# A change to a kernel

A Trainium2 kernel in raw Bass. Each change is traced through the code before it is run; then its result is given, and at the end why.

## The inputs

From the reference program:

~~~python
kernel_name = 'mk_conv_preact_d4_conv_nchw16_r4_758e38'
~~~

The reference program's inputs, by name, type and shape:

~~~text
x: float32 [8, 16, 128, 128]
L0_conv_weights: float32 [16, 16, 3, 3]
L0_conv_biases: float32 [16]
L2_conv_weight: float32 [16, 16, 3, 3]
L3_conv_K: float32 [3, 3, 16, 16]
~~~

## The kernel

This version passes the check below. Parts that the changes do not touch are left out, as marked.

~~~python
import concourse.bass as bass
import numpy as np
from concourse import mybir
from contextlib import ExitStack
B, C, H, W = 8, 16, 128, 128
G = 8
GC = C // G
EPS = 1e-5
TAPS = 3
WIN = 8
OUT_ROWS = WIN - TAPS + 1
NBLK = -(-H // OUT_ROWS)
LAST_ROW = H + 1 - WIN
OP = OUT_ROWS * C
FULL = (NBLK - 1) * OUT_ROWS
SPLIT_G = [(0, 4), (4, 4), (8, 4), (12, 4), (16, 4), (20, 2)]
NG = len(SPLIT_G)
# ... lines 18 to 61 left out
def at(per, b, n=0):
    return b * per + n
def wait(eng, sem, value):
    if isinstance(value, int) and value <= 0:
        return
    eng.wait_ge(sem, value)
# ... lines 68 to 71 left out
def build(nc, x, w0, b0, w2, w3, consts, y, rows_dram):
    x1_dram = nc.dram_tensor("x1_dram", (B, H, C, W), mybir.dt.float32, kind="Internal").ap()
    f32, f32r = mybir.dt.float32, mybir.dt.float32r
    ALU, ACT, AX = mybir.AluOpType, mybir.ActivationFunctionType, mybir.AxisListType
    ctx = ExitStack()
    with ctx:
# ... lines 78 to 81 left out
        def sem(name):
            return ctx.enter_context(nc.semaphore(name))
# ... lines 84 to 103 left out
        class Conv:
            def __init__(self, name, weights, stat, d=None):
# ... lines 106 to 118 left out
                self.s_win = sem(f"win_{name}_loaded")
                self.s_stat = sem(f"stat_{name}_ready")
# ... lines 121 to 123 left out
                self.s_fix = sem(f"win_{name}_fixed")
                self.s_w = sem(f"w_{name}_ready")
                self.s_dh = sem(f"dh_{name}_ready")
                self.s_dl = sem(f"dl_{name}_ready")
                self.s_acc = sem(f"acc_{name}_ready")
                self.s_out = sem(f"out_{name}_ready")
                self.s_chain = sem(f"chain_{name}")
        class Lodger:
            def __init__(self, name, own, win, d, out, w):
                self.name, self.base, self.stat = name, own.base, own.stat
                self.win, self.d, self.out, self.w, self.scaled = win.win, d.d, out.out, w.w, w.scaled
                self.col = sb(f"col_{name}", [128, 16])
                self.mv = sb(f"mv_{name}", [128, 2, 2])
                self.bn = sb(f"bn_{name}", [128, NBLK // 3 + 1, 6])
                self.s_win = own.s_win
                self.s_stat, self.s_sum, self.s_ve, self.s_sd = own.s_stat, own.s_sum, own.s_ve, own.s_sd
                self.s_fix, self.s_w, self.s_dh, self.s_dl = own.s_fix, own.s_w, own.s_dh, own.s_dl
                self.s_acc, self.s_out, self.s_chain = own.s_acc, own.s_out, own.s_chain
# ... lines 142 to 147 stand in the diff
        x2 = sb("x2", [H, C, W])
        DN = sb("DN", [H, C, W])
        DS = sb("DS", [H, C, W])
# ... lines 151 to 155 left out
        tC = sb("tC", [128, 6, G])
        pick = sb("pick", [128, 2, G])
# ... lines 158 to 173 left out
        s_x1st = sem("x1_stored")
        s_x1_pool = sem("x1_rows_0_loaded_by_pool")
        sB_bn, sB_sum, sB_ve, sB_sd = (sem(f"rows_B_{n}") for n in ("stat", "sum", "var", "sqrt"))
        sC_bn, sC_sum, sC_ve, sC_sd = (sem(f"rows_C_{n}") for n in ("stat", "sum", "var", "sqrt"))
# ... lines 178 to 194 left out
        s_x2 = sem("x2_ready")
        s_ycol = sem("y_column_ready")
        s_y = sem("y_stored")
# ... lines 198 to 203 stand in the diff
        ON_SP, ON_ACT, ON_POOL = 0, 1, 2
# ... lines 205 to 213 stand in the diff
        n_y = OUT_ROWS + 1
        n_x1st = NG + 1
        n_xd = WIN + 2
        def is_int(b, n):
            return isinstance(b, int) and b == n
# ... lines 219 to 233 stand in the diff
            elif c is cA2 or c is cA and is_int(b, 3):
                eng.wait_ge(cA.s_acc, NG * (b - 1))
            elif not (c is cA0 or c is cA and is_int(b, 1)):
                wait(eng, c.s_acc, at(NG, b))
# ... lines 238 to 242 left out
        def load_x_rows(sp, b):
            win = A_of(b).win
            sp.wait_ge(cA.s_dl, NG * (b - 1) if is_int(b, 2) or is_int(b, 3) else at(NG, b))
            done = s_x_2 if is_int(b, 2) else cA.s_win
            for r in range(WIN):
                sp.dma_start(win[C * r:C * (r + 1), 1:NBLK - 1, :],
                             by_row(x, b, window_row(1) + r, NBLK - 2)).then_inc(done, 16)
            for k in (0, NBLK - 1):
                h0 = window_row(k)
                lo, hi = max(h0, 0), min(h0 + WIN, H)
                sp.dma_start(win[(lo - h0) * C:(hi - h0) * C, k, :],
                             x[bass.ds(b, 1), :, lo:hi, :].rearrange("b c h w -> (b h) c w")).then_inc(done, 16)
        def load_x(eng, b, queue):
            win = A_of(b).win
            eng.wait_ge(s_zero, b + 1)
            for g in range(NG):
                k0, kn = SPLIT_G[g]
                for k in range(k0, k0 + kn):
                    if k % 3 == queue:
                        h0 = window_row(k)
                        lo, hi = max(h0, 0), min(h0 + WIN, H)
                        eng.dma_start(win[(lo - h0) * C:(hi - h0) * C, k, :],
                                      x[bass.ds(b, 1), :, lo:hi, :].rearrange("b c h w -> (b h) c w"))\
                            .then_inc((s_x01p if queue == ON_POOL else s_x01)[b][g], 16)
        def rows_from_windows(eng, g, queue):
            eng.wait_ge(cA.s_out, g + 1)
            k0, kn = SPLIT_G[g]
            out = cA0.out
            for k in range(k0, k0 + kn):
                if k % 3 == queue and k < NBLK - 1:
                    eng.dma_start(x1[OUT_ROWS * k:OUT_ROWS * (k + 1), :, :], out[:, k, :])\
                        .then_inc(s_x1_pool if queue == ON_POOL else s_x1, 16)
                elif k % 3 == queue:
                    first_row = FULL - (LAST_ROW + 1)
                    eng.dma_start(x1[FULL:H, :, :], out[first_row * C:OP, k, :]).then_inc(s_x1, 16)
        def store_x1(sp, b, g):
            sp.wait_ge(cA.s_out, at(NG, b, g + 1))
            k0, kn = SPLIT_G[g]
# ... lines 281 to 286 left out
            if g == NG - 1:
                first = FULL - (LAST_ROW + 1)
                sp.dma_start(x1_dram[bass.ds(b, 1), FULL:H, :, :].rearrange("b h c w -> (b h c) w"),
                             out[first * C:OP, NBLK - 1, :]).then_inc(s_x1st, 16)
        def load_x1(sp, b):
# ... lines 292 to 294 left out
            sp.wait_ge(s_x1st, at(16 * n_x1st, b))
# ... lines 296 to 306 left out
        def store_x2(sp, b, ch):
            sp.wait_ge(s_x2, at(NCHK, b, ch + 1))
            cs = slice(NMAT * ch, NMAT * (ch + 1))
            sp.dma_start(rows_dram[1:H + 1, cs, :], x2[:, cs, :]).then_inc(s_xs, 16)
        def store_x2_edges(sp, b):
            sp.wait_ge(s_x2, at(NCHK, b, NCHK))
            sp.dma_start(rows_dram[0:1, :, :], x2[H - 1:H, :, :]).then_inc(s_xs, 16)
            sp.dma_start(rows_dram[H + 1:H + 2, :, :], x2[0:1, :, :]).then_inc(s_xs, 16)
        def load_x2(sp, b, g):
            if g == 0:
                wait(sp, cC.s_dl, at(NG, b))
                if is_int(b, 0):
                    sp.wait_ge(cA.s_dl, 3 * NG)
                sp.wait_ge(s_xs, at(16 * n_xs, b, 16 * n_xs))
            k0, kn = SPLIT_G[g]
# ... lines 322 to 325 left out
            sp.dma_start(cC.win[:, k0:k0 + regular, :], windows(OUT_ROWS * k0, regular)).then_inc(cC.s_win, 16)
            if regular < kn:
                sp.dma_start(cC.win[:, NBLK - 1:NBLK, :], windows(LAST_ROW + 1, 1)).then_inc(cC.s_win, 16)
        def windows_from_windows(sp, b):
            sp.wait_ge(cC.s_out, at(NG, b, NG))
            wait(sp, cD.s_dl, at(NG, b))
            o, w, last = cC.out, cD.win, NBLK - 1
            above = window_row(last) - OUT_ROWS * (last - 1)
            below = OUT_ROWS * last - (LAST_ROW + 1)
            sp.dma_start(w[C:C + OP, :, :], o[:, :, :]).then_inc(cD.s_win, 16)
            sp.dma_start(w[0:C, 1:last, :], o[OP - C:OP, 0:last - 1, :]).then_inc(cD.s_win, 16)
            sp.dma_start(w[0:C, last, :], o[above * C:(above + 1) * C, last - 1, :]).then_inc(cD.s_win, 16)
            sp.dma_start(w[(WIN - 1) * C:, 0:last - 1, :], o[0:C, 1:last, :]).then_inc(cD.s_win, 16)
            sp.dma_start(w[(WIN - 1) * C:, last - 1, :], o[below * C:(below + 1) * C, last, :])\
                .then_inc(cD.s_win, 16)
# ... lines 341 to 348 stand in the diff
                a0, a1 = max(k0, 1), min(k1, last)
                sp.dma_start(w[0:C, a0:a1, :], o[OP - C:OP, a0 - 1:a1 - 1, :]).then_inc(s, 16)
                b1 = min(k1, last - 1)
                sp.dma_start(w[(WIN - 1) * C:, k0:b1, :], o[0:C, k0 + 1:b1 + 1, :]).then_inc(s, 16)
            above = window_row(last) - OUT_ROWS * (last - 1)
            below = OUT_ROWS * last - (LAST_ROW + 1)
            sp.dma_start(w[0:C, last, :], o[above * C:(above + 1) * C, last - 1, :]).then_inc(s_tail[-1], 16)
            sp.dma_start(w[(WIN - 1) * C:, last - 1, :], o[below * C:(below + 1) * C, last, :])\
                .then_inc(s_tail[-1], 16)
# ... lines 358 to 364 stand in the diff
            for r in range(OUT_ROWS):
# ... lines 366 to 384 stand in the diff
            if nxt:
                load_x1(sp, i + 1)
            if is_int(i, 1):
                store_x1(sp, 3, 3)
            if has_C:
# ... lines 390 to 398 left out
            if is_int(i, 0):
                for g in range(4):
                    store_x1(sp, 2, g)
            store_x2(sp, i, 0)
            store_x2(sp, i, 1)
# ... lines 404 to 410 stand in the diff
                store_x1(sp, i + 3, 0)
                store_x1(sp, i + 3, 1)
            if has_A and not is_int(i, 0):
# ... lines 414 to 432 left out
        class Chain:
            def __init__(self, eng, s, per, b, done=0):
                self.eng, self.s, self.per, self.b, self.n = eng, s, per, b, done
            def __call__(self, ins):
                self.n += 1
                ins.then_inc(self.s, 1)
                self.eng.wait_ge(self.s, at(self.per, self.b, self.n))
        MEAN, NEG, VE, SD, T1, T2, INV, OUTB, DEV, ADD, SPARE, PART, SUM = 0, 1, 2, 3, 4, 5, 6, 7, 8, 10, 12, 13, 14
        def col(c, j, n=1, rows=128):
            return c.col[0:rows, j:j + n]
# ... lines 443 to 448 left out
        def shares(dve, link, c, b, main, last):
            rows, j = (OP, 2) if is_D(c) else (128, 0)
            link(dve.tensor_tensor(col(c, PART, rows=rows), last, share[0:rows, j + 1:j + 2], ALU.mult))
            dve.scalar_tensor_tensor(col(c, SUM, rows=rows), main, share[0:rows, j:j + 1],
                                     col(c, PART, rows=rows), ALU.mult, ALU.add).then_inc(c.s_stat, 1)
        def win_stats_1(dve, c, b, *parts):
            last = NBLK // 3
            rows, src = (OP, C_of(b).out) if is_D(c) else (128, c.win)
            per = SPLIT_G[0][1]
            for part in parts:
                if c is cA2 and part == 0:
                    dve.wait_ge(s_x_2, 16 * n_xd)
                elif c is cA and not is_int(b, 1) and part == 0:
                    dve.wait_ge(cA.s_win, at(16 * n_xd, b, -2 * 16 * n_xd))
                for j in (range(3), range(3, 6), range(6, last))[part]:
                    if is_D(c):
                        dve.wait_ge(cC.s_out, at(NG, b, (3 * j + 2) // per + 1))
                    elif is_int(b, 0) or is_int(b, 1):
                        for g in range(3 * j // per, (3 * j + 2) // per + 1):
                            dve.wait_ge(s_x01[b][g], 16 * (SPLIT_G[g][1] - on_pool(*SPLIT_G[g])))
                            dve.wait_ge(s_x01p[b][g], 16 * on_pool(*SPLIT_G[g]))
                    dve.bn_stats(c.bn[0:rows, j, :], src[:, 3 * j:3 * j + 3, :])
                if part == 2:
                    link = Chain(dve, c.s_chain, NWIN, b)
                    link(dve.bn_stats(c.bn[0:rows, last, :], src[:, NBLK - 1, :]))
                    dve.memset(col(c, SPARE), 0.0)
                    dve.bn_aggr(c.mv[0:rows, 0, :], c.bn[0:rows, 0:last, :])
                    link(dve.bn_aggr(c.mv[0:rows, 1, :], c.bn[0:rows, last, :]))
                    shares(dve, link, c, b, c.mv[0:rows, 0, 0:1], c.mv[0:rows, 1, 0:1])
                    assert link.n == NWIN_1
        def win_stats_2(dve, c, b):
            link = Chain(dve, c.s_chain, NWIN, b, NWIN_1)
            rows = OP if is_D(c) else 128
# ... lines 482 to 492 left out
            elif is_D(c):
                dve.wait_ge(cD.s_win, at(16 * n_x3, b, 16 * n_x3))
            first = dve.tensor_scalar(c.win[:, 0, :], c.win[:, 0, :], edge_keep[:, 0:1], col(c, ADD),
                                      ALU.mult, ALU.add)
            if is_tail(c, b):
                first.then_inc(s_first, 1)
# ... lines 499 to 502 left out
            if is_tail(c, b):
                dve.wait_ge(s_first, 1)
                dve.memset(col(c, SPARE), 0.0).then_inc(c.s_fix, 1)
            else:
                last_window(dve, c).then_inc(c.s_fix, 1)
            assert link.n == NWIN_1 + NWIN_2
        def last_window(dve, c):
            return dve.tensor_scalar(c.win[:, NBLK - 1, :], c.win[:, NBLK - 1, :], edge_keep[:, 1:2],
                                     col(c, ADD + 1), ALU.mult, ALU.add)
        def win_stats_3(dve, c, b):
            dve.wait_ge(c.s_sum, at(2, b, 2))
            dve.tensor_scalar(col(c, VE), misc_ps[:, c.stat + 1:c.stat + 2], EPS, None, ALU.add)\
                .then_inc(c.s_ve, 1)
        def win_stats_4(dve, c, b):
            link = Chain(dve, c.s_chain, NWIN, b, NWIN_1 + NWIN_2)
            dve.wait_ge(c.s_sd, at(1, b, 1))
            newton(dve, link, col(c, INV), col(c, VE), col(c, SD), col(c, T1), col(c, T2))
# ... lines 520 to 526 stand in the diff
                .then_inc(c.s_w, 1)
        def low_parts(dve, c, b, g):
            k0, kn = SPLIT_G[g]
            dve.wait_ge(c.s_dh, at(NG, b, g + 1))
            dve.scalar_tensor_tensor(c.d[:, 1, k0:k0 + kn, 1:W + 1], c.win[:, k0:k0 + kn, :], col(c, MEAN),
                                     c.d[:, 0, k0:k0 + kn, 1:W + 1].bitcast(f32),
                                     ALU.subtract, ALU.subtract).then_inc(c.s_dl, 1)
        def low_parts_pool(pool, c, b, g):
            k0, kn = SPLIT_G[g]
            pool.wait_ge(c.s_dh, at(NG, b, g + 1))
            pool.tensor_tensor(c.d[:, 1, k0:k0 + kn, 1:W + 1], c.win[:, k0:k0 + kn, :],
                               c.d[:, 0, k0:k0 + kn, 1:W + 1].bitcast(f32), ALU.subtract).then_inc(c.s_dl, 1)
        def high_parts(act, c, b, g):
            k0, kn = SPLIT_G[g]
            if is_D(c):
                if isinstance(b, int) and b + 4 >= B:
                    act.wait_ge(cA.s_acc, NG * B)
                else:
                    act.wait_ge(cA.s_acc, at(NG, b + 4, g + 1))
            if is_tail(c, b) and g == 2:
                act.wait_ge(s_tail[1], 16 * n_tail[1])
            if is_tail(c, b) and g == 4:
                act.wait_ge(s_tail[2], 16 * n_tail[2])
            if is_tail(c, b) and g == 5:
# ... lines 551 to 561 stand in the diff
                ins = act.activation(c.win[:, k0:k0 + kn, :], c.win[:, k0:k0 + kn, :], ACT.Identity,
                                     bias=col(c, NEG))
            ins.then_inc(c.s_dh, 1)
        def win_mean(pe, c, b):
            rows = OP if is_D(c) else 128
            pe.wait_ge(c.s_stat, at(2, b, 1))
            pe.matmul(misc_ps[:, c.stat:c.stat + 1], same_group[0:rows, :], col(c, SUM, rows=rows),
                      start=True, stop=True).then_inc(c.s_sum, 1)
        def win_var(pe, c, b):
            rows = OP if is_D(c) else 128
            pe.wait_ge(c.s_stat, at(2, b, 2))
            pe.matmul(misc_ps[:, c.stat + 1:c.stat + 2], same_group[0:rows, :], col(c, SUM, rows=rows),
                      start=True, stop=True).then_inc(c.s_sum, 1)
# ... lines 575 to 580 left out
        def row_stats_2(dve, link, st, dev, s_bn, s_sum, at_col, t, b):
# ... lines 582 to 592 left out
            dve.tensor_tensor(sq, sq, halves[:, :, 2], ALU.add).then_inc(s_bn, 1)
        def row_stats_3(dve, link, s_sum, s_ve, at_col, t, b):
# ... lines 595 to 598 left out
            dve.tensor_scalar(t[:, 2, :], t[:, 4, :], EPS, None, ALU.add).then_inc(s_ve, 1)
# ... lines 600 to 615 left out
        def row_mean_C(pe, b):
            row_mean(pe, stC, sC_bn, sC_sum, M_ROWC, b)
        def row_var_C(pe, b):
            row_var(pe, devC, sC_bn, sC_sum, M_ROWC, b)
        def conv_before(c, b):
# ... lines 621 to 627 stand in the diff
            if g == 0:
                pe.wait_ge(c.s_w, at(1, b, 1))
            pe.wait_ge(c.s_dl, at(NG, b, g + 1))
            if is_C(c):
                pe.wait_ge(s_pad, at(NG, b, g + 1))
            if g >= 2:
                pe.wait_ge(c.s_out, at(NG, b, g - 1))
            elif conv_before(c, b) is not None:
                other, image = conv_before(c, b)
                pe.wait_ge(other.s_out, at(NG, image, NG - 1 + g))
            n = 0
            for dx in range(TAPS):
                for wp, dp in ((0, 0), (0, 1), (1, 0)):
                    ins = pe.matmul(conv_ps[g % 2][0:OP, 0:kn, :], c.w[:, wp, dx * OP:(dx + 1) * OP],
                                    c.d[:, dp, k0:k0 + kn, dx:dx + W], start=n == 0, stop=n == 8)
                    n += 1
            ins.then_inc(c.s_acc, 1)
        def conv_out(act, c, b, g):
            k0, kn = SPLIT_G[g]
            act.wait_ge(c.s_acc, at(NG, b, g + 1))
            if g == 0:
                if c is cA2:
                    act.wait_ge(s_x1, x1_moved(1))
                    act.wait_ge(s_x1_pool, 16 * n_x1_pool)
                elif c is cA and not is_int(b, 1):
# ... lines 653 to 659 stand in the diff
                if c is cD:
                    wait(act, s_y, at(16 * n_y, b))
            wn = W - 1 if is_D(c) else W
            act.activation(c.out[:, k0:k0 + kn, 0:wn], conv_ps[g % 2][0:OP, 0:kn, 0:wn], ACT.Identity,
                           bias=col(c, OUTB, rows=OP)).then_inc(c.s_out, 1)
        def copy_column(pool, out, in_):
            p, *n = out.shape
            ones = ones_all[0:p, 0:int(np.prod(n))]
            if len(n) == 3:
                ones = ones.rearrange("p (a k o) -> p a k o", a=n[0], o=1)
            else:
                ones = ones.unsqueeze(2)
# ... lines 672 to 679 stand in the diff
            return SEGS * r + j + 1
        per_z = SEGS * ROUNDS
        per_zh = (STEPS - 1) * ROUNDS
        KEEP_Q = (3, 4, 5, 6, 7, 8)
        def groups_at(part, *slots, first=0):
            return {q: (part, first + n) for n, q in enumerate(slots)}
        D_SLOTS, C_SLOTS, A_SLOTS = (1, 2, 3, 5, 6, 7), (9, 10, 11, 13, 14, 15), (17, 18, 19, 21, 22, 23)
        FILL = {
            "start": {**groups_at("A2", 4, 6, 8, 10, 12, 14), **groups_at("A", 17, 19, 21, 23)},
# ... lines 689 to 697 stand in the diff
        def filler(i, q):
            part, g = FILL[kind_of(i)].get(q, (None, None))
            if part is None:
                return None
            b = {"D": i - 2, "C": i - 1, "A": i + 3, "A2": 2, "A3": 3}[part]
            return {"D": cD, "C": cC, "A": cA, "A2": cA2, "A3": cA}[part], b, g
        def pe_slot(pe, b, q):
            s, r, j = place(q)
            ch = 2 * r + s
            if j == 0:
                pe.wait_ge(s_DS, at(NCHK, b, ch + 1))
                wait(pe, s_x2, at(NCHK, b, ch - 1 if r else s - 1))
# ... lines 710 to 732 left out
        def pe_norm_T(pe, b, ch, out=None):
            pe.wait_ge(s_DN, at(NCHK, b, ch + 1))
            if out is None:
                out = spare_ps
                wait(pe, s_Ta, at(NCHK, b, ch))
# ... lines 738 to 752 left out
        def pe_cycle(pe, i, has_D, has_C, has_A, nxt, load):
            for q in range(SLOTS):
# ... lines 755 to 771 left out
                if has_A and q == 14:
                    win_var(pe, cA, i + 3)
                if nxt and q == 16:
                    pe_norm_T(pe, i + 1, 3)
                if nxt and q == 19:
# ... lines 777 to 802 stand in the diff
        def win_sqrt(act, c, b):
            act_sqrt(act, c.s_ve, c.s_sd, col(c, SD), col(c, VE), b)
# ... lines 805 to 816 left out
        def act_cycle(act, i, has_D, has_C, has_A, nxt, load):
            for q in range(SLOTS):
# ... lines 819 to 828 left out
                if is_int(i, 0) and q == 2:
                    win_sqrt(act, cA2, 2)
                if is_int(i, 0) and q in (1, 2, 3, 5, 7, 9):
                    high_parts(act, cA2, 2, (1, 2, 3, 5, 7, 9).index(q))
                if has_A and q == 14:
# ... lines 834 to 865 stand in the diff
        def dve_slot(dve, b, q):
            s, r, j = place(q)
            if j < STEPS - 1:
                dve.wait_ge(s_zh[s], at(per_zh, b, (STEPS - 1) * r + j + 1))
                dve.scalar_tensor_tensor(zl[s][:, :, :], z[s][:, :, :], ROOT[j], zh[s][:, :, :].bitcast(f32),
                                         ALU.mult, ALU.subtract).then_inc(s_zl[s], 1)
# ... lines 872 to 903 left out
        def dve_x2_scale(dve, b):
            if not is_int(b, 0):
                dve.wait_ge(s_x2, at(NCHK, b))
            dve.wait_ge(s_chainB, at(NROW_B, b, NROW_B))
            dve.tensor_scalar(sx[:, :], tB[:, 4, :], -float(2 ** STEPS), None, ALU.mult)
        def dve_rows_C_mean(dve, b):
# ... lines 910 to 925 stand in the diff
            row_stats_2(dve, link, stB, devB, sB_bn, sB_sum, M_ROWB, tB, b)
            return link
# ... lines 928 to 933 left out
        def stationary(dve, c, dy):
# ... lines 935 to 937 left out
            dve.tensor_tensor(
# ... lines 939 to 941 left out
                ALU.mult).then_inc(s_toep, 1)
            dve.wait_ge(s_toep, n)
            if dy:
                dve.tensor_tensor(base, base, tmp, ALU.add).then_inc(s_toep, 1)
                dve.wait_ge(s_toep, n + 1)
        def dve_cycle(dve, i, has_D, has_C, has_A, nxt, load):
            for q in range(SLOTS):
# ... lines 949 to 1007 left out
                if has_A and q == 15:
                    win_stats_4(dve, cA, i + 3)
                    win_weights(dve, cA, i + 3)
                if nxt and q == 17:
                    dve_abs(dve, i + 1, 3)
# ... lines 1013 to 1034 stand in the diff
                    dve.wait_ge(s_x2, at(NCHK, i, NCHK))
        def dve_end(dve):
# ... lines 1037 to 1059 stand in the diff
            if not is_int(b, 0):
                pool.wait_ge(s_z[ch % 2], at(per_z, b - 1, n_z(ch // 2, 0)))
            gs = slice(ch * NMAT // GC, (ch + 1) * NMAT // GC)
# ... lines 1063 to 1067 left out
        def pool_DS(pool, b, ch):
# ... lines 1069 to 1071 left out
            pool.tensor_tensor(DS[:, cs, :], DN[:, cs, :], scl[:, 1, cs].unsqueeze(2).broadcast_to([128, NMAT, 128]),
                               ALU.mult).then_inc(s_DS, 1)
        def pool_pads(pool, b, *groups):
            for g in groups:
                k0, kn = SPLIT_G[g]
                pool.wait_ge(cC.s_dl, at(NG, b, g + 1))
                d = cC.d[:, :, k0:k0 + kn, :]
                copy_column(pool, d[:, :, :, 0:1], d[:, :, :, W:W + 1].bitcast(f32))
                copy_column(pool, d[:, :, :, W + 1:W + 2], d[:, :, :, 1:2].bitcast(f32)).then_inc(s_pad, 1)
        def pool_cycle(pool, i, has_D, has_C, has_A, nxt, load):
# ... lines 1082 to 1102 left out
                pool_DN(pool, i + 1, 3)
            if has_C:
                pool_pads(pool, i - 1, 5)
# ... lines 1106 to 1112 stand in the diff
                low_parts_pool(pool, cA, i + 3, 3)
                low_parts_pool(pool, cA, i + 3, 4)
            if nxt:
                pool_DS(pool, i + 1, 0)
                pool_DS(pool, i + 1, 1)
            if has_A:
                low_parts_pool(pool, cA, i + 3, 5)
# ... lines 1120 to 1126 stand in the diff
            cycle(eng, 0, False, False, True, True, True)
            cycle(eng, 1, False, True, True, True, True)
            with eng.Fori(2, B - 4) as i:
                cycle(eng, i, True, True, True, True, True)
            cycle(eng, B - 4, True, True, True, True, False)
# ... lines 1132 to 1134 left out
        def load_taps(sp, c):
            sp.dma_start(c.compact[:, :, :, :].rearrange("p y x c -> p (y x c)"),
                         bass.AP(tensor=c.weights.tensor, offset=c.weights.offset,
                                 ap=[[0, WIN], [TAPS * TAPS * C, C], [1, TAPS * TAPS * C]]))\
                .then_inc(s_wld if c is cA else s_wrest, 16)
        @block.sync
        def _(sp):
# ... lines 1142 to 1146 left out
            sp.dma_start(bias[:, :], bass.AP(tensor=b0.tensor, offset=b0.offset,
                                             ap=[[0, OUT_ROWS], [1, C], [1, 1]])).then_inc(s_wrest, 16)
            load_x(sp, 1, ON_SP)
            load_x_rows(sp, 2)
            for g in range(NG):
                rows_from_windows(sp, g, ON_SP)
            load_x_rows(sp, 3)
            for g in range(NG):
                store_x1(sp, 1, g)
# ... lines 1156 to 1166 stand in the diff
        def _(pool):
            load_x(pool, 0, ON_POOL)
            pool.memset(ones_mean[:, :], 1.0 / (GC * W)).then_inc(s_init, 1)
            pool.memset(ones_var[:, :], 1.0 / (GC * H * W)).then_inc(s_init, 1)
            pool.memset(ones_all[:, :], 1.0).then_inc(s_init, 1)
            for c in (cA, cA0):
                pool.memset(c.d[:, :, :, 0:1].bitcast(f32), 0.0).then_inc(s_init, 1)
                pool.memset(c.d[:, :, :, W + 1:W + 2].bitcast(f32), 0.0).then_inc(s_init, 1)
            load_x(pool, 1, ON_POOL)
            for g in range(NG):
                rows_from_windows(pool, g, ON_POOL)
            for ch in range(NCHK):
                pool_DN(pool, 0, ch)
# ... lines 1180 to 1191 stand in the diff
            load_x(act, 1, ON_ACT)
            win_sqrt(act, cA0, 0)
            for g in range(NG):
                high_parts(act, cA0, 0, g)
# ... lines 1196 to 1227 left out
        def _(dve):
            for c in (cA0, cA, cD):
                dve.memset(c.win[:, 0, :], 0.0)
                dve.memset(c.win[:, NBLK - 1, :], 0.0).then_inc(s_zero, 1)
# ... lines 1232 to 1296 left out
~~~

## The check

Each version is built for the chip and then run in the instruction-level simulator with its race detector on. The run must end, and the outputs must be finite and agree with the reference within bounds. A version can fail by a data race, a semaphore race, a deadlock, NaN or inf, wrong values, a read of memory that it has not written, or a refusal by the build. The simulator fills memory that was never written with NaN and refuses most reads of bytes that still belong to an earlier tile.

## Change 1, to the kernel above

~~~diff
--- before.py
+++ after.py
@@ -142,6 +142,8 @@
         cA, cC = Conv("A", w0, M_A), Conv("C", w2, None)
         cD = Conv("D", w3, M_D, cA.d)
         cA0, cA2 = Lodger("A0", cA, cC, cC, cC, cC), Lodger("A2", cA, cC, cC, cC, cC)
+        cC7 = Lodger("C7", cC, cC, cC, cA, cC)
+        cD7 = Lodger("D7", cD, cA, cA, cC, cA)
         s_pad = sem("pad_C_ready")
         bias = sb("bias", [OP, 1])
         x1 = sb("x1", [H, C, W])
@@ -198,6 +200,7 @@
         s_yrow = sem("y_last_row_stored")
         s_y_sp = sem("last_y_stored_by_sp")
         s_y_pool = sem("y_stored_by_pool")
+        s_y_act = sem("last_y_stored_by_act")
         s_first, s_last = sem("first_window_fixed"), sem("last_window_fixed")
         s_tail = [sem(f"last_win_D{p}_loaded") for p in range(3)]
         block = ctx.enter_context(nc.Block())
@@ -205,9 +208,6 @@
         def on_pool(k0, kn):
             return sum(k % 3 == ON_POOL for k in range(k0, k0 + kn))
         n_x1_pool = on_pool(0, NBLK)
-        SP_Y, POOL_Y = (0, 2, 4, 5), (1, 3)
-        def windows_of(groups):
-            return sum(SPLIT_G[g][1] for g in groups)
         n_xs = NCHK + 2
         n_x2 = NG + 1
         n_x3 = 5
@@ -219,15 +219,15 @@
         def A_of(b):
             return cA0 if is_int(b, 0) else cA2 if is_int(b, 2) else cA
         def C_of(b):
-            return cC
+            return cC7 if is_int(b, B - 1) else cC
         def D_of(b):
-            return cD
+            return cD7 if is_int(b, B - 1) else cD
         def is_A(c):
             return c in (cA, cA0, cA2)
         def is_C(c):
-            return c is cC
+            return c in (cC, cC7)
         def is_D(c):
-            return c is cD
+            return c in (cD, cD7)
         def conv_done(eng, c, b):
             if is_int(b, 0) and is_C(c):
                 eng.wait_ge(cA.s_acc, 3 * NG)
@@ -341,8 +341,8 @@
         TAIL = [(k0, k1, min(k1 // SPLIT_G[0][1] + 1, NG)) for k0, k1 in ((0, 9), (9, 18), (18, NBLK))]
         n_tail = [3, 3, 5]
         def windows_from_windows_last(sp):
-            o, w, last = cC.out, cD.win, NBLK - 1
-            sp.wait_ge(cD.s_dl, NG * (B - 1))
+            o, w, last = cC7.out, cD7.win, NBLK - 1
+            sp.wait_ge(cA.s_dl, NG * B)
             for (k0, k1, groups), s in zip(TAIL, s_tail):
                 sp.wait_ge(cC.s_out, at(NG, B - 1, groups))
                 sp.dma_start(w[C:C + OP, k0:k1, :], o[:, k0:k1, :]).then_inc(s, 16)
@@ -358,7 +358,7 @@
         def y_rows(b, lo, hi):
             return y[bass.ds(b, 1), :, lo:hi, :].rearrange("b c h w -> (b h) c w")
         def store_y_last_row(sp, b):
-            sp.dma_start(y_rows(b, H - 1, H), cC.out[OP - C:OP, NBLK - 1, :]).then_inc(s_yrow, 16)
+            sp.dma_start(y_rows(b, H - 1, H), C_of(b).out[OP - C:OP, NBLK - 1, :]).then_inc(s_yrow, 16)
         def store_y_rows(sp, b):
             sp.wait_ge(cD.s_out, at(NG, b, NG))
             sp.wait_ge(s_ycol, at(1, b, 1))
@@ -366,19 +366,18 @@
                 sp.dma_start(by_row(y, b, r, NBLK - 1), cD.out[C * r:C * (r + 1), 0:NBLK - 1, :]).then_inc(s_y, 16)
             first = FULL - (LAST_ROW + 1)
             sp.dma_start(y_rows(b, FULL, H - 1), cD.out[first * C:OP - C, NBLK - 1, :]).then_inc(s_y, 16)
-        def store_y(sp, b, groups, done):
-            def rows(lo, hi):
-                return y_rows(b, lo, hi)
-            wait(sp, s_ycol, at(1, b, 1))
-            for g in groups:
-                k0, kn = SPLIT_G[g]
-                wait(sp, cD.s_out, at(NG, b, g + 1))
-                for k in reversed(range(k0, k0 + kn)):
-                    if k < NBLK - 1:
-                        sp.dma_start(rows(OUT_ROWS * k, OUT_ROWS * (k + 1)), cD.out[:, k, :]).then_inc(done, 16)
-                    else:
-                        first = FULL - (LAST_ROW + 1)
-                        sp.dma_start(rows(FULL, H - 1), cD.out[first * C:OP - C, k, :]).then_inc(done, 16)
+        def store_y(eng, b, g, queue, done):
+            if g == 0:
+                eng.wait_ge(s_ycol, b + 1)
+            eng.wait_ge(cD.s_out, at(NG, b, g + 1))
+            k0, kn = SPLIT_G[g]
+            out = D_of(b).out
+            for k in range(k0, k0 + kn):
+                if k % 3 == queue and k < NBLK - 1:
+                    eng.dma_start(y_rows(b, OUT_ROWS * k, OUT_ROWS * (k + 1)), out[:, k, :]).then_inc(done, 16)
+                elif k % 3 == queue:
+                    first = FULL - (LAST_ROW + 1)
+                    eng.dma_start(y_rows(b, FULL, H - 1), out[first * C:OP - C, k, :]).then_inc(done, 16)
         def sp_cycle(sp, i, has_D, has_C, has_A, nxt, load):
             if is_int(i, 0):
                 keep_x1(sp, i)
@@ -404,7 +403,7 @@
             if is_int(i, 0):
                 store_x1(sp, 2, 4)
                 store_x1(sp, 2, 5)
-            if has_C and not (is_int(i, B - 1) and LAST_C < NG):
+            if has_C and not is_int(i, B - 1):
                 windows_from_windows(sp, i - 1)
                 store_y_last_row(sp, i - 1)
             if has_A:
@@ -520,7 +519,10 @@
         def win_weights(dve, c, b):
             conv_weights(dve, Chain(dve, c.s_chain, NWIN, b, NWIN - 2), c, b, col(c, INV))
         def conv_weights(dve, link, c, b, inv):
-            conv_done(dve, c, b)
+            if c is cD7:
+                dve.wait_ge(cA.s_acc, NG * B)
+            else:
+                conv_done(dve, c, b)
             link(dve.scalar_tensor_tensor(c.scaled[:, :], c.base[:, :], inv, residual, ALU.mult, ALU.add))
             link(dve.tensor_copy(c.w[:, 0, :], c.scaled[:, :]))
             dve.tensor_tensor(c.w[:, 1, :], c.scaled[:, :], c.w[:, 0, :].bitcast(f32), ALU.subtract)\
@@ -551,11 +553,14 @@
                 act.wait_ge(s_last, 1)
             if g == 0:
                 act.wait_ge(c.s_fix, at(1, b, 1))
-                conv_done(act, c, b)
+                if c is not cD7:
+                    conv_done(act, c, b)
                 if c is cA:
                     wait(act, cD.s_acc, at(NG, b, -4 * NG))
                 if is_C(c):
                     act.wait_ge(c.s_win, at(16 * n_x2, b, 16 * n_x2))
+            if c is cD7:
+                act.wait_ge(cD.s_acc, at(NG, b, g + 1 - NG))
             ins = act.activation(c.d[:, 0, k0:k0 + kn, 1:W + 1], c.win[:, k0:k0 + kn, :], ACT.Identity,
                                  bias=col(c, NEG))
             if low_by_pool(c, b):
@@ -621,7 +626,13 @@
             if is_A(c):
                 return None if is_int(b, 0) else (cC, b - 4) if not isinstance(b, int) or b >= 4 else (cA, b - 1)
             if is_C(c):
+                if is_int(b, B - 1):
+                    return cC, b - 1
                 return (cA, 3) if is_int(b, 0) else (cD, b - 1)
+            if is_int(b, B - 2):
+                return cC, b + 1
+            if is_int(b, B - 1):
+                return cD, b - 1
             return (cA, b + 4) if not isinstance(b, int) or b + 4 < B else (cC, b)
         def conv_group(pe, c, b, g):
             k0, kn = SPLIT_G[g]
@@ -653,7 +664,9 @@
                     act.wait_ge(s_x1st, at(16 * n_x1st, b, -16 * n_x1st))
                 if is_C(c) and is_int(b, 0):
                     act.wait_ge(s_x1st, 16 * n_x1st * 2)
-                if c is cC:
+                if c is cC7:
+                    act.wait_ge(s_x1st, 16 * n_x1st * (B - 1))
+                if c is cC or c is cD7:
                     wait(act, cD.s_win, at(16 * n_x3, b))
                     wait(act, s_ycol, at(1, b))
                     wait(act, s_yrow, at(16, b))
@@ -672,8 +685,13 @@
             return pool.tensor_tensor(out, in_, ones, ALU.mult)
         def y_column(pool, i):
             pool.wait_ge(cC.s_out, at(NG, i, NG))
-            wait(pool, s_y, at(16 * n_y, i))
-            copy_column(pool, cD.out[:, :, W - 1:W], cC.out[:, :, W - 1:W]).then_inc(s_ycol, 1)
+            if is_int(i, B - 1):
+                pool.wait_ge(cD.s_stat, 2 * i - 1)
+                pool.wait_ge(cD.s_win, 16 * n_x3 * i)
+                pool.wait_ge(s_yrow, 16 * i)
+            else:
+                wait(pool, s_y, at(16 * n_y, i))
+            copy_column(pool, D_of(i).out[:, :, W - 1:W], C_of(i).out[:, :, W - 1:W]).then_inc(s_ycol, 1)
         def place(q):
             return q % 2, q // (2 * SEGS), (q // 2) % SEGS
         def n_z(r, j):
@@ -689,9 +707,9 @@
             "second": {**groups_at("A3", 2, 5, first=4), **groups_at("C", *C_SLOTS), **groups_at("A", *A_SLOTS)},
             "full": {**groups_at("D", *D_SLOTS), **groups_at("C", *C_SLOTS), **groups_at("A", *A_SLOTS)},
             "late": {**groups_at("D", *D_SLOTS), **groups_at("C", 9, 11, 13, 15, 17, 19)},
-            "last": {**groups_at("D", *D_SLOTS), **groups_at("C", 9, 11, 13, 15, 17, 19)},
+            "last": {**groups_at("D", 1, 3, 5, 7, 10, 13), **groups_at("C", 16, 20)},
         }
-        LAST_C = NG
+        LAST_C = 2
         def kind_of(i):
             return {0: "start", 1: "second", B - 3: "late", B - 2: "late", B - 1: "last"}.get(i, "full") \
                 if isinstance(i, int) else "full"
@@ -777,26 +795,34 @@
                     pe_norm_sums(pe, i + 1)
                 if nxt and q == 20:
                     pe_norm_spread(pe, i + 1)
-                if has_C and q == 22:
+                if has_C and not is_int(i, B - 1) and q == 22:
                     win_mean(pe, cD, i - 1)
-                if has_C and q == 23:
+                if has_C and not is_int(i, B - 1) and q == 23:
                     win_var(pe, cD, i - 1)
                 pe_slot(pe, i, q)
                 pe_filler(pe, i, q)
         def pe_end(pe):
             i = B - 1
+            for g in range(LAST_C, NG):
+                conv_group(pe, cC, i - 1, g)
+                if g == LAST_C:
+                    row_mean_C(pe, i)
+                if g == LAST_C + 1:
+                    row_var_C(pe, i)
+            for g in range(NG):
+                conv_group(pe, cC7, i, g)
+                if g == 0:
+                    win_mean(pe, cD, i - 1)
+                if g == 3:
+                    win_var(pe, cD, i - 1)
             for g in range(NG):
                 conv_group(pe, cD, i - 1, g)
                 if g == 0:
-                    row_mean_C(pe, i)
-                if g == 1:
-                    row_var_C(pe, i)
-            for g in range(NG):
-                conv_group(pe, cC, i, g)
-            win_mean(pe, cD, i)
-            win_var(pe, cD, i)
-            for g in range(NG):
-                conv_group(pe, cD, i, g)
+                    win_mean(pe, cD7, i)
+                if g == 2:
+                    win_var(pe, cD7, i)
+            for g in range(NG):
+                conv_group(pe, cD7, i, g)
         def act_sqrt(act, s_ve, s_sd, out, in_, b):
             act.wait_ge(s_ve, at(1, b, 1))
             act.activation(out, in_, ACT.Sqrt).then_inc(s_sd, 1)
@@ -834,32 +860,52 @@
                     win_sqrt(act, cA, i + 3)
                 if nxt and q == 17:
                     act_sqrt(act, sB_ve, sB_sd, tB[:, 3, :], tB[:, 2, :], i + 1)
-                if has_C and q == 22:
+                if has_C and not is_int(i, B - 1) and q == 22:
                     high_parts(act, cD, i - 1, 0)
-                if has_C and q == 23:
+                if has_C and not is_int(i, B - 1) and q == 23:
                     win_sqrt(act, cD, i - 1)
                     high_parts(act, cD, i - 1, 1)
         def act_end(act):
             i = B - 1
-            conv_out(act, cD, i - 1, 0)
+            for g in range(LAST_C, NG):
+                conv_out(act, cC, i - 1, g)
+                if g == LAST_C + 1:
+                    act_sqrt(act, sC_ve, sC_sd, tC[:, 3, :], tC[:, 2, :], i)
+            for g in range(3):
+                high_parts(act, cC7, i, g)
+            conv_out(act, cC7, i, 0)
+            high_parts(act, cC7, i, 3)
+            conv_out(act, cC7, i, 1)
+            high_parts(act, cC7, i, 4)
+            high_parts(act, cC7, i, 5)
+            conv_out(act, cC7, i, 2)
+            high_parts(act, cD, i - 1, 0)
+            conv_out(act, cC7, i, 3)
+            win_sqrt(act, cD, i - 1)
+            high_parts(act, cD, i - 1, 1)
+            conv_out(act, cC7, i, 4)
             high_parts(act, cD, i - 1, 2)
             high_parts(act, cD, i - 1, 3)
-            conv_out(act, cD, i - 1, 1)
+            conv_out(act, cC7, i, 5)
             high_parts(act, cD, i - 1, 4)
             high_parts(act, cD, i - 1, 5)
-            act_sqrt(act, sC_ve, sC_sd, tC[:, 3, :], tC[:, 2, :], i)
+            conv_out(act, cD, i - 1, 0)
+            conv_out(act, cD, i - 1, 1)
+            high_parts(act, cD7, i, 0)
+            high_parts(act, cD7, i, 1)
             conv_out(act, cD, i - 1, 2)
-            for g in range(3, NG):
-                conv_out(act, cD, i - 1, g)
-                high_parts(act, cC, i, 2 * g - 6)
-                high_parts(act, cC, i, 2 * g - 5)
-            for g in range(NG):
-                conv_out(act, cC, i, g)
-            win_sqrt(act, cD, i)
-            for g in range(NG):
-                high_parts(act, cD, i, g)
-            for g in range(NG):
-                conv_out(act, cD, i, g)
+            win_sqrt(act, cD7, i)
+            high_parts(act, cD7, i, 2)
+            conv_out(act, cD, i - 1, 3)
+            high_parts(act, cD7, i, 3)
+            conv_out(act, cD, i - 1, 4)
+            high_parts(act, cD7, i, 4)
+            conv_out(act, cD, i - 1, 5)
+            high_parts(act, cD7, i, 5)
+            for g in range(NG):
+                conv_out(act, cD7, i, g)
+                store_y(act, i, g, ON_ACT, s_y_act)
+            act.wait_ge(s_y_act, 16 * sum(k % 3 == ON_ACT for k in range(NBLK)))
         NROW_B = NROW + 1
         perN = 3
         perRC = NROW + 7
@@ -910,16 +956,17 @@
             link = Chain(dve, s_chainC, perRC, b)
             row_stats_2(dve, link, stC, devC, sC_bn, sC_sum, M_ROWC, tC, b)
             link(dve.tensor_tensor(pick[:, 0, :], tC[:, 0, :], onehot, ALU.mult))
-            link(dve.tensor_reduce(col(cC, MEAN), pick[:, 0, :], AX.X, ALU.add))
-            dve.tensor_scalar(col(cC, NEG), col(cC, MEAN), -1.0, None, ALU.mult).then_inc(cC.s_fix, 1)
-            link(dve.tensor_copy(col(cC, OUTB), col(cC, MEAN)))
+            c = C_of(b)
+            link(dve.tensor_reduce(col(c, MEAN), pick[:, 0, :], AX.X, ALU.add))
+            dve.tensor_scalar(col(c, NEG), col(c, MEAN), -1.0, None, ALU.mult).then_inc(c.s_fix, 1)
+            link(dve.tensor_copy(col(c, OUTB), col(c, MEAN)))
             return link
         def dve_rows_C_scale(dve, link, b):
             row_stats_4(dve, link, sC_sd, tC, b)
             link(dve.tensor_tensor(pick[:, 1, :], tC[:, 1, :], onehot, ALU.mult))
-            link(dve.tensor_reduce(col(cC, INV), pick[:, 1, :], AX.X, ALU.add))
+            link(dve.tensor_reduce(col(C_of(b), INV), pick[:, 1, :], AX.X, ALU.add))
         def dve_rows_C_weights(dve, link, b):
-            conv_weights(dve, link, cC, b, col(cC, INV))
+            conv_weights(dve, link, C_of(b), b, col(C_of(b), INV))
             assert link.n == perRC, link.n
         def dve_rows_B_mean(dve, b):
             link = Chain(dve, s_chainB, NROW_B, b)
@@ -1013,22 +1060,22 @@
                     dve_rows_B_end(dve, link_B, i + 1)
                 if nxt and q == 18:
                     dve_norm_top(dve, i + 1)
-                if has_C and q == 18:
+                if has_C and not is_int(i, B - 1) and q == 18:
                     win_stats_1(dve, cD, i - 1, 0)
                 if nxt and q == 19:
                     dve_norm_scale(dve, i + 1)
-                if has_C and q == 19:
+                if has_C and not is_int(i, B - 1) and q == 19:
                     win_stats_1(dve, cD, i - 1, 1)
-                if has_C and q == 20:
+                if has_C and not is_int(i, B - 1) and q == 20:
                     win_stats_1(dve, cD, i - 1, 2)
                 if q == 20:
                     dve.wait_ge(s_x2, at(NCHK, i, 2))
                     row_stats_1(dve, x2, stC, sC_bn, 0)
-                if has_C and q == 21:
+                if has_C and not is_int(i, B - 1) and q == 21:
                     win_stats_2(dve, cD, i - 1)
-                if has_C and q == 22:
+                if has_C and not is_int(i, B - 1) and q == 22:
                     win_stats_3(dve, cD, i - 1)
-                if has_C and q == 23:
+                if has_C and not is_int(i, B - 1) and q == 23:
                     win_stats_4(dve, cD, i - 1)
                     win_weights(dve, cD, i - 1)
                 if q == 23:
@@ -1037,23 +1084,31 @@
             i = B - 1
             row_stats_1(dve, x2, stC, sC_bn, 1)
             link_C = dve_rows_C_mean(dve, i)
+            win_stats_1(dve, cD, i - 1, 0)
             row_stats_3(dve, link_C, sC_sum, sC_ve, M_ROWC, tC, i)
             dve_rows_C_scale(dve, link_C, i)
+            win_stats_1(dve, cD, i - 1, 1)
             dve_rows_C_weights(dve, link_C, i)
-            for g in range(NG):
-                low_parts(dve, cC, i, g)
-            win_stats_1(dve, cD, i, 0, 1, 2)
-            win_stats_2(dve, cD, i)
-            win_stats_3(dve, cD, i)
-            win_stats_4(dve, cD, i)
-            win_weights(dve, cD, i)
+            win_stats_1(dve, cD, i - 1, 2)
+            for g in range(NG):
+                low_parts(dve, cC7, i, g)
+            win_stats_2(dve, cD, i - 1)
+            win_stats_1(dve, cD7, i, 0)
+            win_stats_3(dve, cD, i - 1)
+            win_stats_4(dve, cD, i - 1)
+            win_weights(dve, cD, i - 1)
+            win_stats_1(dve, cD7, i, 1, 2)
+            win_stats_2(dve, cD7, i)
+            win_stats_3(dve, cD7, i)
+            win_stats_4(dve, cD7, i)
+            win_weights(dve, cD7, i)
             for g in range(NG):
                 if g == 4:
                     dve.wait_ge(s_tail[2], 16 * n_tail[2])
-                    last_window(dve, cD).then_inc(s_last, 1)
+                    last_window(dve, cD7).then_inc(s_last, 1)
                 if g == 5:
                     dve.wait_ge(s_last, 1)
-                low_parts(dve, cD, i, g)
+                low_parts(dve, cD7, i, g)
         def pool_DN(pool, b, ch):
             if ch == 0:
                 pool.wait_ge(sB_bn, at(2, b, 2))
@@ -1106,7 +1161,7 @@
             if has_A:
                 low_parts_pool(pool, cA, i + 3, 0)
                 low_parts_pool(pool, cA, i + 3, 1)
-            if has_C:
+            if has_C and not is_int(i, B - 1):
                 y_column(pool, i - 1)
             if has_A:
                 low_parts_pool(pool, cA, i + 3, 2)
@@ -1120,7 +1175,7 @@
             if nxt:
                 pool_DS(pool, i + 1, 2)
                 pool_DS(pool, i + 1, 3)
-            if has_C:
+            if has_C and not is_int(i, B - 1):
                 low_parts_pool(pool, cD, i - 1, 0)
                 low_parts_pool(pool, cD, i - 1, 1)
         def cycles(eng, cycle):
@@ -1156,11 +1211,15 @@
             cycles(sp, sp_cycle)
             for g in range(NG):
                 load_x2(sp, B - 1, g)
+            windows_from_windows(sp, B - 2)
+            store_y_last_row(sp, B - 2)
+            windows_from_windows_last(sp)
             store_y_rows(sp, B - 2)
-            windows_from_windows_last(sp)
-            store_y_last_row(sp, B - 1)
-            store_y(sp, B - 1, SP_Y, s_y_sp)
-            sp.wait_ge(s_y_sp, 16 * windows_of(SP_Y))
+            for g in range(NG):
+                store_y(sp, B - 1, g, ON_SP, s_y_sp)
+                if g == 0:
+                    store_y_last_row(sp, B - 1)
+            sp.wait_ge(s_y_sp, 16 * sum(k % 3 == ON_SP for k in range(NBLK)))
             sp.wait_ge(s_y, 16 * n_y * (B - 1))
             sp.wait_ge(s_yrow, 16 * B)
         @block.gpsimd
@@ -1180,12 +1239,14 @@
             for ch in range(NCHK):
                 pool_DS(pool, 0, ch)
             cycles(pool, pool_cycle)
-            for g in range(2, NG):
+            y_column(pool, B - 2)
+            pool_pads(pool, B - 1, 0, 1, 2, 3, 4, 5)
+            for g in range(NG):
                 low_parts_pool(pool, cD, B - 2, g)
-            pool_pads(pool, B - 1, 0, 1, 2, 3, 4, 5)
             y_column(pool, B - 1)
-            store_y(pool, B - 1, POOL_Y, s_y_pool)
-            pool.wait_ge(s_y_pool, 16 * windows_of(POOL_Y))
+            for g in range(NG):
+                store_y(pool, B - 1, g, ON_POOL, s_y_pool)
+            pool.wait_ge(s_y_pool, 16 * on_pool(0, NBLK))
         @block.scalar
         def _(act):
             load_x(act, 0, ON_ACT)
~~~

### Trace

1. The diff, hunk by hunk.
- Lodgers `cC7` (win, d, w of cC; out of cA) and `cD7` (win, d, w of cA; out of cC). Both share the semaphores of cC and cD; col, mv and bn are their own.
- New semaphore `s_y_act`; `SP_Y`, `POOL_Y` and `windows_of` go.
- `C_of`, `D_of`, `is_C`, `is_D` learn the lodgers.
- `windows_from_windows_last`: cC7.out to cD7.win, after `cA.s_dl`.
- `store_y_last_row` and `store_y`: new sources, three queues by `k % 3`.
- `conv_weights`, `high_parts`, `conv_before`, `conv_out`, `y_column`: new waits for image 7.
- `FILL["last"]` and `LAST_C = 2`: C6 groups 2 to 5 move to the end.
- The `*_end` functions and the SP and Pool tails are reordered: C6, C7, D6, D7.

2. cC7.out is cA.out. Do the x1 stores of image 7 still read it? Image 0 goes to SBUF x1; images 1 to 7 use `s_x1st`. `act.wait_ge(s_x1st, 16 * n_x1st * (B - 1))` is 7 images, all of them. Closed.

3. cC7.d and cC7.w are those of C6. `conv_done` reaches `wait(eng, c.s_acc, at(NG, b))`, which is 42, so all of C6 is multiplied before ACT or DVE overwrites. `load_x2(7)` waits for `cC.s_dl` 42. The pads of C7 wait for `cC.s_dl` 43 and up, which follow that ACT wait. Closed.

4. cD7.win is cA.win. `sp.wait_ge(cA.s_dl, NG * B)` is 48, so A7's low parts have read it. Rows 0:C of window 0 and the last row of window 21 are not loaded, but image A left finite values there; the edge multiply and add treats them. Its weights sit in cA.w, and `dve.wait_ge(cA.s_acc, NG * B)` follows A7's last matmul.

5. cD7.out is cC.out. Readers of image 6 there: five window DMAs (`cD.s_win` 560), the row store (`s_yrow` 112), the column copy (`s_ycol` 7) and DVE's bn_stats. `conv_out` for cD7 waits for the first three with b = 7. DVE's stats come before the `s_fix` that ACT has already waited for. `y_column(7)` writes column 127 after `cD.s_stat` 13, 560 and 112; `conv_out` writes columns 0 to 126. Closed.

6. cD7.d is cA.d, and so is cD.d, so D6 and D7 share it. `act.wait_ge(cD.s_acc, at(NG, b, g + 1 - NG))` gives 37 for g = 0, 39 for g = 2, 42 for g = 5. Each is the end of D6's matmuls for that same group, and groups are disjoint in k. The data of one group is protected.

7. This is a per-group release, where before `conv_done` required 42 (all of D6) for group 0. What else did that wait order? The counter `cD.s_dl` has two producers: Pool for D6, `low_parts_pool(pool, cD, B - 2, g)`, values 37 to 42, and DVE for D7, `low_parts(dve, cD7, i, g)`, values 43 to 48. The wait in `conv_group` is `pe.wait_ge(c.s_dl, at(NG, b, g + 1))`: 40, 41, 42 for D6 groups 3, 4, 5.

8. Can DVE's first D7 increment land before Pool's last D6 one? DVE reaches `low_parts(cD7, 7, 0)` after `win_weights(cD7)`, which follows `win_stats_4` and its `s_sd` 8. ACT posts that in `win_sqrt(act, cD7, i)`, after `conv_out(act, cD, i - 1, 2)`. That needs D6's matmul group 2, hence `cD.s_dl` 39, hence Pool groups 0 to 2. The wait on `cD.s_acc` in front of `s_dh` 43 is for 37.

9. Does another wait on DVE's path bring in Pool groups 3 to 5? `win_stats_2` for D7 has `s_sum` 15 from PE, issued after D6 group 0, and the tail loads depend on C7. `win_stats_3` needs `win_var(pe, cD7, i)`, issued after D6 group 2. `win_weights` waits for `cA.s_acc`. `low_parts` waits for `s_dh`. None names Pool's later work. ACT's own high parts for D6 groups 3 to 5 are earlier in its queue, but they only permit Pool's subtraction; they do not show it has ended.

10. So with Pool at 39, DVE may add one and make 40. PE's wait for D6 group 3 then passes on D7's increment, and d[:, 1, 12:16] may not yet be written by Pool. The increments of two engines are unordered and a wait can be met by either. Could later D7 increments be held? D7 groups 1 and 2 need `cD.s_acc` 38 and 39 only, so up to three stray increments are possible. The Trainium skill treats the engines as independent processors ordered only by semaphores, so nothing else separates them.

11. Deadlock at the end? PE stops at `win_mean(cD)` after C7 group 0; DVE posts `cD.s_stat` 13 before low parts of C7. ACT's `high_parts(cD, 6, 0)` waits for `s_fix` 7, after DVE's six C7 lows, whose ACT high parts precede it. PE at `win_mean(cD7)` needs `cC.s_out` 48, posted by ACT before D6's `conv_out`. ACT's `win_sqrt(cD7)` needs `win_var` after D6 group 2, and conv_outs 0 and 1 precede it. No cycle.

12. PSUM: `conv_before` gives (cC, 6), (cC, 7), (cD, 6) for C7, D6, D7; with 41 and 42 or 47 and 48 each matches the last use of `conv_ps[g % 2]`. misc_ps for D7 is written after `s_stat` 15, when DVE has read D6's variance.

13. Stores: k % 3 splits 22 windows as 8, 7, 7 and the final waits use the same sums. Window 21 is SP's. `store_y` waits for `s_ycol` 8 and its group. `s_y` ends at seven images, `s_yrow` at eight. Closed.

14. The left-out bodies of `is_tail` and `low_by_pool` cannot be checked, but Pool plainly does D6's lows and DVE D7's.

15. Forecast: layouts, bank reuse and liveness hold. The one fault is `cD.s_dl`: D7's DVE increments are not ordered after D6's Pool increments 40 to 42, while PE waits on those values. A semaphore race is expected ahead of any wrong value. The stale read of d that it permits is second, and depends on the schedule.

Verdict before the run: it fails with a semaphore race (chance of passing: 19 in 100).

### Result

The version failed with a semaphore race.

~~~text
SemaphoreRace: DVE (I-4649) increments semaphore 138:dl_D_ready from 42 to 43 and is not ordered after PE (I-8325)'s wait for it >= 40, which can be met by Pool (I-1166) (incremented it to 40) and also by this update: on hardware the wait may pass after either.
~~~

## Trying a fix

Steps 7 to 10 found this. PE's wait for 40 is D6 group 3, Pool's increment to 40 belongs to that group, and DVE's 42 to 43 is D7 group 0. DVE needs a wait for all Pool increments, 42, before its first D7 low part.

~~~diff
--- before.py
+++ after.py
@@ -1103,4 +1103,5 @@
             win_stats_4(dve, cD7, i)
             win_weights(dve, cD7, i)
+            dve.wait_ge(cD.s_dl, NG * (B - 1))
             for g in range(NG):
                 if g == 4:
~~~

At 42 all of Pool's D6 increments have been made, so every D7 increment from DVE follows the increments that PE's waits for 40 to 42 count. Pool reaches 42 from ACT's D6 high parts, which need no DVE work behind the new wait, so no cycle forms. The per-group ACT release stays. The remaining risk is a fault that this race hid, perhaps in the left-out `is_tail` or `low_by_pool`. Chance of passing: 83 in 100.

The patched version passed the check.

The run confirms that the added `dve.wait_ge(cD.s_dl, NG * (B - 1))` cures the fault in the simulator; the patched version was not run on a chip. DVE adds to the counter only after all six of Pool's D6 increments, so real order is supplied. What it gives up is the overlap of DVE's first D7 low parts with Pool's last D6 ones. ACT's per-group release stays.

## Why change 1 failed

For a wait for at least a count, an increment it did not count is safe if ordered after the wait or after the increments it counted; the race detector's message reports one ordered after neither. Before the change, `conv_done` held D7's high parts in ACT and its weights in DVE until D6's last matmul, past PE's waits.

A chip could be harmed (not run): PE could multiply a group whose low part is unfinished; the Trainium skill's overview says engines synchronize only through semaphores.

The trace in hindsight. The forecast was right, and by the real cause. Steps 7 to 9 decided it: two producers on `cD.s_dl`, and DVE's path proving only 39.

Step 10 is false in one bound: "up to three stray increments are possible". Once PE passes 40 wrongly, `cD.s_acc` reaches 40 and can release D7 group 3, so the code permits a fourth (not run). Its main claim stands, and step 15's stale read is a consequence of the same race.

The pass of the patched version, which adds one wait, supports steps 2 to 6 and 11 to 13 for the simulator. Step 14 rests on left-out bodies; nothing in the cause needed them.

To carry over. When a whole-image wait is loosened to a per-group one, check each semaphore that successive images share: if different engines or DMAs increment it, the later image's increments must still be ordered after the earlier image's increments, or after the waits that count them.
